# A change to a kernel

A Trainium2 kernel in raw Bass. Each change is traced through the code before it is run; then its result is given, and at the end why.

## The inputs

From the reference program:

~~~python
kernel_name = 'mk_gnn_resnorm_d1_gnn_r32_53ad30'
_drawn_inputs = setup_inputs
def setup_inputs(seed: int=0):
    np.random.seed(seed)
    _w = jnp.asarray
    def _rec_inputs():
        import jax
        import jax.numpy as jnp
        _gk = jax.random.key(seed)
        x = -0.0005121 + 1.001 * jax.random.normal(jax.random.fold_in(_gk, 1), (3125, 64), jnp.float32)
        _s = jax.random.randint(jax.random.fold_in(_gk, 2), (25000,), 0, 3125, jnp.int32)
        _d = jax.random.randint(jax.random.fold_in(_gk, 3), (25000,), 0, 3125, jnp.int32)
        _loop = jnp.arange(3125, dtype=jnp.int32)
        src = jnp.concatenate([_s, _d, _loop])
        dst = jnp.concatenate([_d, _s, _loop])
        _o = jnp.argsort(dst, stable=True)
        src = src[_o]
        dst = dst[_o]
        edge_weight1 = 0.000614103 + 0.999867 * jax.random.normal(jax.random.fold_in(_gk, 12), (53125, 1), jnp.float32)
        return (x, src, dst, edge_weight1)
    x, src, dst, edge_weight1 = _rec_inputs()
    def _L0_gnn_setup():
        import jax, jax.numpy as jnp
        import numpy as np
        N_NODES = 50000
        N_EDGES = 25000
        IN_C, HID_C, OUT_C = (64, 128, 64)
        def _mp_layer(x, src, dst, edge_attr, W, b):
            n = x.shape[0]
            loops = jnp.arange(n, dtype=src.dtype)
            src2 = jnp.concatenate([src, loops])
            dst2 = jnp.concatenate([dst, loops])
            ea2 = jnp.concatenate([edge_attr, jnp.zeros((n, edge_attr.shape[1]), dtype=edge_attr.dtype)], axis=0)
            x_i = x[dst2]
            x_j = x[src2]
            msg = jnp.concatenate([x_i, x_j, ea2], axis=1) @ W + b
            agg = jax.ops.segment_sum(msg, dst2, num_segments=n)
            return jax.nn.relu(agg)
        key = jax.random.key(seed)
        k = jax.random.split(key, 8)
        x = jax.random.normal(k[0], (N_NODES, IN_C), dtype=jnp.float32)
        edge_index = jax.random.randint(k[1], (2, N_EDGES), 0, N_NODES, dtype=jnp.int64)
        edge_attr = jax.random.normal(k[2], (N_EDGES, 1), dtype=jnp.float32)
        s1 = 1.0 / np.sqrt(2 * IN_C + 1)
        s2 = 1.0 / np.sqrt(2 * HID_C + 1)
        W1 = jax.random.uniform(k[3], (2 * IN_C + 1, HID_C), jnp.float32, -s1, s1)
        b1 = jax.random.uniform(k[4], (HID_C,), jnp.float32, -s1, s1)
        W2 = jax.random.uniform(k[5], (2 * HID_C + 1, OUT_C), jnp.float32, -s2, s2)
        b2 = jax.random.uniform(k[6], (OUT_C,), jnp.float32, -s2, s2)
        return {'x': x, 'edge_index': edge_index, 'edge_attr': edge_attr, 'W1': W1, 'b1': b1, 'W2': W2, 'b2': b2}
    _L0_gnn_all = _L0_gnn_setup()
    _L0_gnn_in = {k: v for k, v in _L0_gnn_all.items() if k in ('W1', 'b1', 'W2', 'b2')}
    del _L0_gnn_all
    return {'x': x, 'src': src, 'dst': dst, 'edge_weight1': edge_weight1, 'L0_gnn_W1': _L0_gnn_in['W1'], 'L0_gnn_b1': _L0_gnn_in['b1'], 'L0_gnn_W2': _L0_gnn_in['W2'], 'L0_gnn_b2': _L0_gnn_in['b2']}
def setup_inputs(seed=0):
    import zlib
    import numpy as np
    out = dict(_drawn_inputs(seed))
    spreads = {}
    factors = {}
    for name, (base, spread) in spreads.items():
        noise = np.random.default_rng([zlib.crc32(name.encode()), seed]).standard_normal(out[name].shape)
        drawn = base * np.exp(spread * noise) if base else spread * noise
        out[name] = jnp.asarray(drawn.astype(out[name].dtype))
    for name, factor in factors.items():
        out[name] = (out[name] * factor).astype(out[name].dtype)
    return out
~~~

## The kernel

This version passes the check below. Parts that the changes do not touch are left out, as marked.

~~~python
import concourse.bass as bass
from concourse import mybir
from contextlib import ExitStack
FP32 = mybir.dt.float32
BF16 = mybir.dt.bfloat16
I32 = mybir.dt.int32
ALU = mybir.AluOpType
ACT = mybir.ActivationFunctionType
AX = mybir.AxisListType
N = 3125
C = 64
HID = 128
Q = 125
G = N // Q
EPS = 1e-5
SLOTS = 128
WD = 5
# ... lines 18 to 24 stand in the diff
KW = 26
ROUND = 12582912.0
BATCHES = ((0, 6), (6, 12), (12, 18), (18, 23), (23, 25))
def gnn(nc, x, dst, edges, edge_attr, W1, b1, W2, b2, out, E):
    EC = E // Q
    BG = max(b - a for a, b in BATCHES)
    with ExitStack() as ctx:
        def sb(name, shape, dt):
            return ctx.enter_context(nc.sbuf_tensor(name, shape, dt))
        def pb(name, shape, dt):
# ... lines 35 to 41 stand in the diff
        w2c = sb("w2c", [HID, 2 * C], FP32)
        bw2 = sb("bw2", [2, C], FP32)
        ident = sb("ident", [128, 128], FP32)
        iota2 = sb("iota2", [128, SLOTS, 2], BF16)
        thr = sb("thr", [Q, J], FP32)
        ones = sb("ones", [Q, EC], BF16)
        x_nat = sb("x_nat", [Q, G, C], FP32)
        base = sb("base", [Q, G, C], FP32)
        stats = sb("stats", [Q, G, 2], FP32)
        adj = sb("adj", [128, G * G * Q + 1], BF16)
        adj4 = adj[:, 0:G * G * Q].rearrange("p (g h e) -> p g h e", g=G, h=G)
        free = [G * G * Q]
        def tail(shape, dt):
            n = 1
            for s in shape[1:]:
                n *= s
            n *= 2 if dt in (FP32, I32) else 1
            free[0] -= n + n % 2
            ap = adj[0:shape[0], free[0] - free[0] % 2:free[0] - free[0] % 2 + n]
            free[0] -= free[0] % 2
            if dt is not BF16:
                ap = ap.bitcast(dt)
# ... lines 64 to 75 stand in the diff
        off_idx = tail([Q, J], I32)
# ... lines 77 to 83 stand in the diff
        w_f = tail([Q, J, SLOTS], FP32)
        p_f = tail([Q, J, SLOTS], FP32)
        m_f = tail([Q, J, SLOTS], FP32)
        key_f = tail([Q, J, SLOTS], FP32)
        se_w = tail([Q, J, WD], FP32)
        se_junk = tail([Q, J * WD, SLOTS], BF16)
        assert free[0] >= 13 * G * Q
        keyl = sb("keyl", [128, G, KW], BF16)
# ... lines 92 to 100 stand in the diff
        vt = sb("vt", [2, Q], FP32)
# ... lines 102 to 120 stand in the diff
        def bank2(g):
            return pset[(g // 2) % 3][:, g % 2, 0:PW]
        MW = C + 2
        BANK_GROUPS = 512 // MW
        NBANK = -(-G // BANK_GROUPS)
        gz_dram = nc.dram_tensor("gz_scratch", [N, C], FP32, kind="Internal").ap()
        deg_sum = sb("deg_sum", [Q, 1], FP32)
        ones_f = sb("ones_f", [Q, 1], FP32)
        flag = sb("flag", [1, 1], I32)
        free[0] = G * G * Q
        g_edges = tail([Q, EC, 2], I32)
        g_attr = tail([Q, EC], FP32)
# ... lines 133 to 142 left out
        ge = tail([Q, G, C], FP32)
# ... lines 144 to 150 left out
        flag_ready = sem("flag_ready")
        g_sems = {n: sem("g_" + n) for n in (
            "loaded", "consts", "idx_ready", "attr_ready0", "attr_ready1", "gathered0", "gathered1",
            "oh_ready0", "oh_ready1", "chunk_done0", "chunk_done1", "dst_ready", "acc_done", "sum_ready",
# ... lines 155 to 170 stand in the diff
        sampm_ready = sem("sampm_ready")
        rowidx_ready = sem("rowidx_ready")
        off_ready = sem("off_ready")
        key_ready = sem("key_ready")
        keyt_done = sem("keyt_done")
        keys_ready = sem("keys_ready")
        xs_act = sem("xs_act")
        xs_dve = sem("xs_dve")
        se_ready = sem("se_ready")
# ... lines 180 to 182 left out
        evac = [sem(f"evac{s}") for s in range(4)]
        acc_done = sem("acc_done")
# ... lines 185 to 191 left out
        zs_ready = sem("zs_ready")
        z3_ready = sem("z3_ready")
        base_ready = sem("base_ready")
        pch = sem("pool_chain")
        acc2_done = sem("acc2_done")
# ... lines 197 to 245 stand in the diff
            gp.iota(thr[:, :], [[Q * WD, J]], base=0, channel_multiplier=WD,
                    allow_small_or_imprecise_dtypes=True).then_inc(consts, 1)
            gp.wait_ge(consts, 2)
            gp.affine_select(out=ident[:, :], in_=ident[:, :], compare_op=ALU.not_equal, fill=1.0,
                             base=0, pattern=[[-1, 128]], channel_multiplier=1).then_inc(consts, 1)
            gp.memset(ones[:, :], 1.0).then_inc(consts, 1)
            gp.memset(ones_f[:, :], 1.0)
            gp.iota(iota2[:, :, :], [[1, SLOTS], [0, 2]], base=0, channel_multiplier=0,
                    allow_small_or_imprecise_dtypes=True).then_inc(consts, 1)
            gp.memset(keyl[:, :, SINGLE + 1:SINGLE + 2], 0.0).then_inc(consts, 1)
# ... lines 256 to 273 stand in the diff
                gp.wait_ge(acc_read, h + 1)
                if h >= 1:
                    gp.wait_ge(t_ready, h)
# ... lines 277 to 296 stand in the diff
            gp.wait_ge(o_out[1], 16 * (len(BATCHES) // 2))
            missed = gp.value_load(flag[0:1, 0:1], min_val=0, max_val=1)
            with gp.If(missed):
                gp.memset(g_free[:, 0:1], 0.0).then_inc(g_sems["base_ready"], 1)
                gp.memset(g_free[:, 1:2], 0.0).then_inc(g_sems["z_stored"], 16)
                gp.memset(g_zero[:, :], 0.0).then_inc(g_sems["consts"], 1)
                gp.memset(g_msg[:, C + 1:C + 2], 1.0).then_inc(g_sems["consts"], 1)
                gp.iota(g_iota[:, :], [[1, N]], base=0, channel_multiplier=0,
                        allow_small_or_imprecise_dtypes=True).then_inc(g_sems["consts"], 1)
                gp.wait_ge(g_sems["loaded"], 32)
                for layer, table in ((0, x), (1, gz_dram)):
                    if layer:
                        gp.wait_ge(g_sems["z_stored"], 16 * (G + 1))
# ... lines 310 to 320 left out
                              .then_inc(g_sems["base_ready"], 1)
        @block.vector
        def _(dve):
            chain = [0]
            def link(ins):
                chain[0] += 1
                ins.then_inc(dch, 1)
                dve.wait_ge(dch, chain[0])
            dve.wait_ge(samp_in, 16)
            dve.tensor_copy(samp_b, samp.broadcast_to([Q, Q])).then_inc(sampb_ready, 1)
# ... lines 331 to 367 stand in the diff
                if g >= 1:
                    dve.wait_ge(built[s], g)
                    if s == 0:
                        dve.wait_ge(built[3], g)
                for oh, key, width in ((ohl, keyl, SLOTS), (ohr, keyr, G * WD)):
                    ins = dve.tensor_tensor(
                        out=oh[s][:, :, :, :],
                        in0=iota2[:, 0:width, :].unsqueeze(1).broadcast_to([128, n, width, 2]),
                        in1=key[:, g, k0:k0 + 2 * n].rearrange("p (q o k) -> p q o k", o=1, k=2)
# ... lines 377 to 405 stand in the diff
            def flink(ins):
                fc[0] += 1
                ins.then_inc(fch, 1)
                dve.wait_ge(fch, fc[0])
# ... lines 410 to 416 stand in the diff
                    dve.wait_ge(acc2_done, g + 1)
                    dve.tensor_reduce(f_o[:, g - a, :], bank2(g)[0:Q, :].rearrange("p (t c) -> p c t", t=3),
                                      AX.X, ALU.add).then_inc(acc2_read, 1)
                dve.wait_ge(acc2_read, b)
                if i == 0:
                    dve.wait_ge(base_ready, G)
                flink(dve.tensor_tensor(p, o, base[:, a:b, :], ALU.add))
# ... lines 424 to 432 stand in the diff
                flink(dve.tensor_tensor(o, p, bc(f_l), ALU.subtract))
                for k in range(n):
                    ins = dve.bn_stats(f_bn[:, k, :], o[:, k, :])
                flink(ins)
# ... lines 437 to 449 stand in the diff
                       .then_inc(flag_ready, 1)
            dve.wait_ge(flag_ready, 1)
            dve.wait_ge(o_out[0], 16 * ((len(BATCHES) + 1) // 2))
            dve.wait_ge(o_out[1], 16 * (len(BATCHES) // 2))
            missed = dve.value_load(flag[0:1, 0:1], min_val=0, max_val=1)
            with dve.If(missed):
                chain = [0]
                def link(ins):
                    chain[0] += 1
                    ins.then_inc(g_sems["fin"], 1)
                    dve.wait_ge(g_sems["fin"], chain[0])
                dve.wait_ge(g_sems["consts"], 3)
                dve.wait_ge(g_sems["loaded"], 32)
# ... lines 463 to 469 left out
                    dve.wait_ge(g_sems["acc_done"], layer + 1)
# ... lines 471 to 478 left out
                            dve.wait_ge(g_sems["base_ready"], g + 1)
# ... lines 480 to 487 left out
                            dve.wait_ge(g_sems["zs_ready"], g + 1)
                            dve.scalar_tensor_tensor(out=t1[:, :], in0=dense[0:Q, C:2 * C], scalar=g_v[:, 0:1],
                                                     in1=zs[:, 0:C], op0=ALU.mult, op1=ALU.add).then_inc(g_sems["t1_ready"], 1)
                dve.wait_ge(g_sems["base_ready"], G + 1)
# ... lines 492 to 505 left out
                link(dve.tensor_reduce(gs[:, :], ge[:, :, :], AX.X, ALU.add))
                dve.wait_ge(g_sems["fin_act"], 4)
                link(dve.reciprocal(gm[:, :], gw[:, :]))
# ... lines 509 to 526 stand in the diff
                    w0 = SINGLE * WD
                    act.activation(adj4[:, g, :, w0:w0 + WD],
                                   dense[:, 0:G * WD].rearrange("p (h e) -> p h e", h=G), ACT.Copy)\
                       .then_inc(evac[3], 1)
# ... lines 531 to 535 left out
            for g in range(-1, G + 1):
# ... lines 537 to 547 left out
                if h >= 0:
                    act.wait_ge(h_ready, h + 1)
# ... lines 550 to 570 stand in the diff
            missed = act.value_load(flag[0:1, 0:1], min_val=0, max_val=1)
            with act.If(missed):
                with act.Fori(0, G) as g:
# ... lines 574 to 579 left out
                    act.wait_ge(g_sems["base_ready"], g + 1)
                    act.wait_ge(g_sems["z_stored"], 16 * (g + 1))
                    act.activation(zs[:, :], dense[0:Q, 0:3 * C], ACT.Copy).then_inc(g_sems["zs_ready"], 1)
                act.wait_ge(g_sems["fin"], 4)
                act.activation(ge[:, :, :], go[:, :, :], ACT.Exp).then_inc(g_sems["fin_act"], 1)
                act.wait_ge(g_sems["fin"], 5)
                act.activation(gw[:, :], gs[:, :], ACT.Ln).then_inc(g_sems["fin_act"], 1)
                act.wait_ge(g_sems["fin"], 10)
                act.activation(ge[:, :, :], go[:, :, :], ACT.Square).then_inc(g_sems["fin_act"], 1)
                act.wait_ge(g_sems["fin"], 11)
                act.activation(gw[:, :], gs[:, :], ACT.Sqrt, scale=1.0 / C, bias=EPS).then_inc(g_sems["fin_act"], 1)
        @block.tensor
        def _(pe):
            pe.wait_ge(consts, 3)
# ... lines 594 to 607 stand in the diff
                pe.wait_ge(oh_ready[s], g + 1)
                for i in range(8):
                    ins = pe.matmul(
                        pset[s][:, i // 4, 0:4 * WD * G].rearrange("p (h e) -> p h e", h=G)[:, :, i % 4 * WD:(i % 4 + 1) * WD],
                        ohl[s][:, i // 2, :, i % 2], ohr[s][:, i // 2, :, i % 2], start=True, stop=True)
                ins.then_inc(built[s], 1)
            def build_single(g):
                pe.wait_ge(oh_ready[0], g + 1)
                if g >= 3:
# ... lines 617 to 634 stand in the diff
                if g == 0:
                    pe.wait_ge(xs_dve, 2)
                    pe.wait_ge(w_in, 16 * 8)
                if b:
                    build_single(g + 1)
# ... lines 640 to 647 stand in the diff
                        pe.wait_ge(zs_ready, h)
                    pe.transpose(dense[:, 0:Q], u[:, :], ident[0:Q, 0:Q])
                    pe.transpose(dense[0:2, Q:2 * Q], stats[:, h, :], ident[0:Q, 0:Q]).then_inc(t_ready, 1)
                if b:
# ... lines 652 to 677 stand in the diff
                    pe.matmul(dense[0:1, 0:1], deg_sum[:, :], ones_f[:, :], start=True, stop=True).then_inc(degs_ready, 1)
            pe.wait_ge(flag_ready, 1)
            pe.wait_ge(o_out[0], 16 * ((len(BATCHES) + 1) // 2))
            pe.wait_ge(o_out[1], 16 * (len(BATCHES) // 2))
            missed = pe.value_load(flag[0:1, 0:1], min_val=0, max_val=1)
            with pe.If(missed):
                pe.wait_ge(g_sems["consts"], 3)
                for layer in range(2):
# ... lines 686 to 699 left out
                    for b in range(NBANK):
                        ins = pe.matmul(g_acc[b][:, :], g_zero[:, 0:128], g_zero[:, :], start=False, stop=True)
                    ins.then_inc(g_sems["acc_done"], 1)
                    if layer == 0:
                        with pe.Fori(0, G) as g:
                            pe.wait_ge(g_sems["u_ready"], 2 * g + 2)
                            pe.transpose(dense[:, 0:Q], u[:, :], ident[0:Q, 0:Q])
                            pe.transpose(dense[0:2, Q:2 * Q], g_v[:, :], ident[0:Q, 0:Q]).then_inc(g_sems["t_ready"], 1)
                            pe.wait_ge(g_sems["ut_ready"], g + 1)
                            pe.matmul(dense[:, 256:256 + Q], w1c[:, :], ut[:, :], start=True, stop=False)
                            pe.matmul(dense[:, 256:256 + Q], bw1[:, :], vt[:, :], start=False, stop=True).then_inc(g_sems["h_ready"], 1)
# ... lines 711 to 716 stand in the diff
    from concourse import mybir as _mybir
    from concourse.bass_utils import run_bass_kernel_spmd as _run
    nc = _bacc.Bacc("TRN2", target_bir_lowering=False, num_devices=1)
    E = src.shape[0]
    arrays, args = {}, []
    edges = _np.stack([_np.asarray(src), _np.asarray(dst)], axis=1)
    edges = _np.concatenate([edges, _np.full((128, 2), N, edges.dtype)], axis=0)
# ... lines 724 to 734 left out
~~~

## The check

Each version is built for the chip and then run in the instruction-level simulator with its race detector on. The run must end, and the outputs must be finite and agree with the reference within bounds. A version can fail by a data race, a semaphore race, a deadlock, NaN or inf, wrong values, a read of memory that it has not written, or a refusal by the build. The simulator fills memory that was never written with NaN and refuses most reads of bytes that still belong to an earlier tile.

## Change 1, to the kernel above

~~~diff
--- before.py
+++ after.py
@@ -18,7 +18,6 @@
 K = N // WD
 KG = Q // WD
 J = K // Q
-LO = N // G
 PW = 3 * C
 SETS = ((0, 8, 0), (9, 8, 10), (17, 8, 18))
 SINGLE = 8
@@ -35,7 +34,6 @@
             return ctx.enter_context(nc.psum_tensor(name, shape, dt))
         def sem(name):
             return ctx.enter_context(nc.semaphore(name))
-        z3_dram = nc.dram_tensor("z3_scratch", [N, PW], BF16, kind="Internal").ap()
         se_dram = nc.dram_tensor("se_scratch", [N], FP32, kind="Internal").ap()
         w1c = sb("w1c", [128, HID], FP32)
         bw1 = sb("bw1", [2, HID], FP32)
@@ -64,12 +62,10 @@
             if len(shape) == 3:
                 ap = ap.rearrange("p (a b) -> p a b", a=shape[1])
             return ap
-        x_lo = tail([LO, G, C], FP32)
-        x_rest = tail([LO, G, C], FP32)
-        x_rest2 = tail([LO, G, C], FP32)
+        x_rest = tail([Q, G, C], FP32)
         samp = tail([Q, 1], I32)
         samp_b = tail([Q, Q], FP32)
-        junk = tail([Q, EC], BF16)
+        junk = tail([Q, J, EC], BF16)
         cnt1 = tail([Q, J], FP32)
         cnt2 = tail([Q, J], FP32)
         row_idx = tail([Q, J], I32)
@@ -77,7 +73,7 @@
         rows = tail([Q, J, EC], I32)
         pairs = tail([Q, J, 2 * SLOTS], I32)
         attrs = tail([Q, J, SLOTS], FP32)
-        lo_q = tail([Q, J, SLOTS], FP32)
+        hi_q = tail([Q, J, SLOTS], FP32)
         lo_f = tail([Q, J, SLOTS], FP32)
         hi_f = tail([Q, J, SLOTS], FP32)
         d_f = tail([Q, J, SLOTS], FP32)
@@ -92,9 +88,9 @@
         keyr = sb("keyr", [128, G, KW], BF16)
         ohl = [sb(f"ohl{s}", [128, 5 if s == 0 else 4, SLOTS, 2], BF16) for s in range(3)]
         ohr = [sb(f"ohr{s}", [128, 5 if s == 0 else 4, G * WD, 2], BF16) for s in range(3)]
-        parts = sb("parts", [LO, G * (PW + 1)], BF16)
-        x3 = parts[:, :].rearrange("p (h c) -> p h c", h=G)
-        z3 = parts[:, 0:G * PW].rearrange("p (h c) -> p h c", h=G)
+        x3_flat = sb("x3", [Q, G * (PW + 1) + 1], BF16)
+        x3 = x3_flat[:, 0:G * (PW + 1)].rearrange("p (g c) -> p g c", g=G)
+        z3 = sb("z3", [Q, G, PW], BF16)
         s_sum = sb("s_sum", [Q, C], FP32)
         u = sb("u", [Q, 2 * C], FP32)
         ut = sb("ut", [2 * C, Q], FP32)
@@ -102,19 +98,30 @@
         ht = sb("ht", [HID, Q], FP32)
         zs = sb("zs", [Q, 3 * C], FP32)
         zr = sb("zr", [Q, C], FP32)
-        zp = sb("zp", [Q, PW], BF16)
         t1 = sb("t1", [Q, C], FP32)
         t2 = sb("t2", [Q, C], FP32)
-        f_o = sb("f_o", [Q, BG, C], FP32)
-        f_p = sb("f_p", [Q, BG, C], FP32)
-        f_e = sb("f_e", [Q, BG, C], FP32)
-        f_v = sb("f_v", [Q, 2, BG, C], FP32)
-        f_m = sb("f_m", [Q, BG], FP32)
-        f_s = sb("f_s", [Q, BG], FP32)
-        f_l = sb("f_l", [Q, BG], FP32)
-        f_bn = sb("f_bn", [Q, BG, 6], FP32)
-        f_mv = sb("f_mv", [Q, BG, 2], FP32)
-        f_r = sb("f_r", [Q, BG], FP32)
+        used = [0]
+        def late(shape):
+            n = 2
+            for d in shape[1:]:
+                n *= d
+            ap = x3_flat[:, used[0]:used[0] + n].bitcast(FP32)
+            used[0] += n
+            if len(shape) == 3:
+                ap = ap.rearrange("p (a b) -> p a b", a=shape[1])
+            return ap
+        f_o = late([Q, BG, C])
+        f_p = late([Q, BG, C])
+        f_e = late([Q, BG, C])
+        f_v = [late([Q, BG, C]) for _ in range(2)]
+        f_m = late([Q, BG])
+        f_s = late([Q, BG])
+        f_l = late([Q, BG])
+        f_bn = late([Q, BG, 6])
+        f_mv = late([Q, BG, 2])
+        f_r = late([Q, BG])
+        f_g = late([Q, BG])
+        assert used[0] <= G * (PW + 1)
         pset = [pb(f"pset{s}", [128, 2, 512], FP32) for s in range(3)]
         acc = pb("acc", [128, 512], FP32)
         dense = pb("dense", [128, 512], FP32)
@@ -155,16 +162,13 @@
             "u_ready", "t_ready", "ut_ready", "h_ready", "ht_ready", "zp_ready", "zs_ready", "t1_ready",
             "base_ready", "z_stored", "fin", "fin_act", "out_stored")}
         samp_in = sem("samp_in")
-        xlo_in = sem("xlo_in")
         w_in = sem("w_in")
         xnat_in = sem("xnat_in")
         rows_in = [sem(f"rows_in{j}") for j in range(J)]
         pairs_in = [sem(f"pairs_in{j}") for j in range(J)]
         attrs_in = [sem(f"attrs_in{j}") for j in range(J)]
-        se_out = sem("se_out")
-        se_in = sem("se_in")
-        z_out = sem("z_out")
-        z_in = sem("z_in")
+        se_out = [sem(f"se_out{j}") for j in range(J)]
+        se_in = [sem(f"se_in{j}") for j in range(J)]
         o_out = [sem("o_out0"), sem("o_out1")]
         consts = sem("consts")
         sampb_ready = sem("sampb_ready")
@@ -197,49 +201,8 @@
         acc2_read = sem("acc2_read")
         fch = sem("final_chain")
         fact = sem("final_act")
+        at = {}
         block = ctx.enter_context(nc.Block())
-        @block.sync
-        def _(sp):
-            with nc.allow_non_contiguous_dma(reason="one target per partition"):
-                sp.dma_start(samp, dst[:, 0:1]).then_inc(samp_in, 16)
-            sp.dma_start(x_lo, x.rearrange("(p h) c -> p h c", p=LO)).then_inc(xlo_in, 16)
-            sp.dma_start(w1c[0:C, :], W1[C:2 * C, :]).then_inc(w_in, 16)
-            sp.dma_start(w1c[C:2 * C, :], W1[0:C, :]).then_inc(w_in, 16)
-            sp.dma_start(bw1[0:1, :], b1.rearrange("(a n) -> a n", a=1)).then_inc(w_in, 16)
-            sp.dma_start(bw1[1:2, :], W1[2 * C:2 * C + 1, :]).then_inc(w_in, 16)
-            sp.dma_start(w2c[:, 0:C], W2[HID:2 * HID, :]).then_inc(w_in, 16)
-            sp.dma_start(w2c[:, C:2 * C], W2[0:HID, :]).then_inc(w_in, 16)
-            sp.dma_start(bw2[0:1, :], b2.rearrange("(a n) -> a n", a=1)).then_inc(w_in, 16)
-            sp.dma_start(bw2[1:2, :], W2[2 * HID:2 * HID + 1, :]).then_inc(w_in, 16)
-            sp.dma_start(x_nat[:, :, :], x.rearrange("(g q) c -> q g c", q=Q)).then_inc(xnat_in, 16)
-            sp.wait_ge(se_ready, J * WD)
-            with nc.allow_non_contiguous_dma(reason="one number per node"):
-                sp.dma_start(se_dram.rearrange("(j p r) -> p j r", p=Q, r=WD), se_w).then_inc(se_out, 16)
-                sp.wait_ge(se_out, 16)
-                sp.dma_start(stats[:, :, 1], se_dram.rearrange("(g q) -> q g", q=Q)).then_inc(se_in, 16)
-            for h in range(G):
-                sp.wait_ge(z3_ready, h + 1)
-                sp.dma_start(z3_dram[h * Q:(h + 1) * Q, :], zp[:, :]).then_inc(z_out, 16)
-            sp.wait_ge(z_out, 16 * G)
-            sp.wait_ge(acc_done, G)
-            sp.dma_start(z3, z3_dram.rearrange("(p h) c -> p h c", p=LO)).then_inc(z_in, 16)
-            for i, (a, b) in enumerate(BATCHES):
-                sp.wait_ge(fch, 11 * (i + 1))
-                sp.dma_start(out[a * Q:b * Q, :].rearrange("(g q) c -> q g c", q=Q),
-                             f_v[:, i % 2, 0:b - a, :]).then_inc(o_out[i % 2], 16)
-            sp.wait_ge(flag_ready, 1)
-            sp.wait_ge(o_out[0], 16 * ((len(BATCHES) + 1) // 2))
-            sp.wait_ge(o_out[1], 16 * (len(BATCHES) // 2))
-            missed = sp.value_load(flag[0:1, 0:1], min_val=0, max_val=1)
-            with sp.If(missed):
-                sp.dma_start(g_edges[:, :, :], edges[0:E, :].rearrange("(p j) t -> p j t", p=Q)).then_inc(g_sems["loaded"], 16)
-                sp.dma_start(g_attr[:, :], edge_attr[0:E, 0].rearrange("(p j) -> p j", p=Q)).then_inc(g_sems["loaded"], 16)
-                with sp.Fori(0, G) as g:
-                    sp.wait_ge(g_sems["zs_ready"], g + 1)
-                    sp.dma_start(gz_dram[bass.ds(g * Q, Q), :], zs[:, 0:C]).then_inc(g_sems["z_stored"], 16)
-                sp.wait_ge(g_sems["fin"], 13)
-                sp.dma_start(out.rearrange("(g q) c -> q g c", q=Q), ge[:, :, :]).then_inc(g_sems["out_stored"], 16)
-                sp.wait_ge(g_sems["out_stored"], 16)
         @block.gpsimd
         def _(gp):
             gp.memset(ident[:, :], 0.0).then_inc(consts, 1)
@@ -256,18 +219,26 @@
             gp.memset(keyr[:, :, SINGLE + 1:SINGLE + 2], 0.0).then_inc(consts, 1)
             gp.memset(x3[:, :, PW:PW + 1], 1.0).then_inc(consts, 1)
             gp.wait_ge(rowidx_ready, 1)
-            for j in range(J):
+            def gather_rows(j):
                 gp.indirect_dma_start(rows[:, j, :], None, dst,
                                       bass.IndirectOffsetOnAxis(row_idx[:, j:j + 1], 0)).then_inc(rows_in[j], 16)
-            for j in range(J):
+            def gather_edges(j):
                 gp.wait_ge(off_ready, j + 1)
                 gp.indirect_dma_start(pairs[:, j, :], None, edges,
                                       bass.IndirectOffsetOnAxis(off_idx[:, j:j + 1], 0)).then_inc(pairs_in[j], 16)
-            for j in range(J):
+            def gather_attrs(j):
                 gp.indirect_dma_start(attrs[:, j, :], None, edge_attr,
                                       bass.IndirectOffsetOnAxis(off_idx[:, j:j + 1], 0)).then_inc(attrs_in[j], 16)
+            for j in range(4):
+                gather_rows(j)
+            gather_edges(0)
+            gather_rows(4)
+            gather_attrs(0)
+            for j in range(1, J):
+                gather_edges(j)
+            for j in range(1, J):
+                gather_attrs(j)
             gp.wait_ge(xnat_in, 16)
-            gp.wait_ge(se_in, 16)
             n = 0
             for h in range(G):
                 deg = stats[:, h, 0:1]
@@ -277,20 +248,18 @@
                 gp.tensor_tensor(u[:, 0:C], s_sum[:, :], x_nat[:, h, :], ALU.add)
                 gp.tensor_scalar(u[:, C:2 * C], x_nat[:, h, :], deg, None, ALU.mult).then_inc(u_ready, 1)
                 gp.wait_ge(zs_ready, h + 1)
-                if h >= 1:
-                    gp.wait_ge(z_out, 16 * h)
-                gp.tensor_copy(zp[:, 0:C], zs[:, 0:C]).then_inc(pch, 1)
+                gp.tensor_copy(z3[:, h, 0:C], zs[:, 0:C]).then_inc(pch, 1)
                 gp.tensor_scalar(t1[:, :], zs[:, C:2 * C], deg, None, ALU.mult).then_inc(pch, 1)
                 gp.wait_ge(pch, n + 1)
-                gp.tensor_tensor(zr[:, :], zs[:, 0:C], zp[:, 0:C], ALU.subtract).then_inc(pch, 1)
+                gp.tensor_tensor(zr[:, :], zs[:, 0:C], z3[:, h, 0:C], ALU.subtract).then_inc(pch, 1)
                 gp.wait_ge(pch, n + 2)
                 gp.tensor_tensor(t2[:, :], t1[:, :], zs[:, 0:C], ALU.add).then_inc(pch, 1)
                 gp.wait_ge(pch, n + 3)
-                gp.tensor_copy(zp[:, C:2 * C], zr[:, :]).then_inc(pch, 1)
+                gp.tensor_copy(z3[:, h, C:2 * C], zr[:, :]).then_inc(pch, 1)
+                gp.wait_ge(pch, n + 5)
+                gp.tensor_tensor(z3[:, h, 2 * C:3 * C], zr[:, :], z3[:, h, C:2 * C], ALU.subtract).then_inc(z3_ready, 1)
                 gp.wait_ge(pch, n + 4)
                 gp.tensor_tensor(base[:, h, :], t2[:, :], zs[:, 2 * C:3 * C], ALU.add).then_inc(base_ready, 1)
-                gp.wait_ge(pch, n + 5)
-                gp.tensor_tensor(zp[:, 2 * C:3 * C], zr[:, :], zp[:, C:2 * C], ALU.subtract).then_inc(z3_ready, 1)
                 n += 5
             gp.wait_ge(flag_ready, 1)
             gp.wait_ge(o_out[0], 16 * ((len(BATCHES) + 1) // 2))
@@ -331,37 +300,44 @@
             dve.wait_ge(sampm_ready, 1)
             dve.wait_ge(consts, 4)
             for j in range(J):
-                ins = dve.scalar_tensor_tensor(out=junk[:, 0:Q], in0=acc[0:Q, 0:Q], scalar=thr[:, j:j + 1],
+                ins = dve.scalar_tensor_tensor(out=junk[:, j, 0:Q], in0=acc[0:Q, 0:Q], scalar=thr[:, j:j + 1],
                                                in1=ones[:, 0:Q], op0=ALU.is_lt, op1=ALU.mult,
                                                accum_out=cnt1[:, j:j + 1])
-                link(ins)
+            link(ins)
             dve.tensor_scalar(row_idx, cnt1, -1.0, 0.0, ALU.add, ALU.max).then_inc(rowidx_ready, 1)
-            dve.wait_ge(xs_act, 1)
-            dve.tensor_tensor(x_rest, x_lo, x3[:, :, 0:C], ALU.subtract).then_inc(xs_dve, 1)
+            dve.wait_ge(rowidx_ready, 1)
             for j in range(J):
                 dve.wait_ge(rows_in[j], 16)
-                link(dve.scalar_tensor_tensor(out=junk[:, :], in0=rows[:, j, :], scalar=thr[:, j:j + 1],
+                link(dve.scalar_tensor_tensor(out=junk[:, j, :], in0=rows[:, j, :], scalar=thr[:, j:j + 1],
                                               in1=ones[:, :], op0=ALU.is_lt, op1=ALU.mult,
                                               accum_out=cnt2[:, j:j + 1]))
                 dve.scalar_tensor_tensor(out=off_idx[:, j:j + 1], in0=row_idx[:, j:j + 1], scalar=float(EC),
                                          in1=cnt2[:, j:j + 1], op0=ALU.mult, op1=ALU.add).then_inc(off_ready, 1)
-            dve.wait_ge(xs_act, 2)
-            dve.tensor_tensor(x3[:, :, 2 * C:PW], x_rest, x3[:, :, C:2 * C], ALU.subtract).then_inc(xs_dve, 1)
-            for j in range(J):
-                dve.wait_ge(pairs_in[j], 16)
-                pv = pairs[:, j, :].rearrange("p (s t) -> p s t", t=2)
-                srcs, dsts = pv[:, :, 0], pv[:, :, 1]
-                dve.tensor_scalar(d_f[:, j, :], dsts, thr[:, j:j + 1], None, ALU.subtract)
-                link(dve.tensor_scalar(lo_q[:, j, :], srcs, 1.0 / G, 0.5 / G - 0.5, ALU.mult, ALU.add))
-                link(dve.tensor_scalar(lo_f[:, j, :], lo_q[:, j, :], ROUND, ROUND, ALU.add, ALU.subtract))
-                dve.scalar_tensor_tensor(out=w_f[:, j, :], in0=d_f[:, j, :], scalar=-float(WD - 1), in1=d_f[:, j, :],
-                                         op0=ALU.add, op1=ALU.mult)
-                link(dve.scalar_tensor_tensor(out=hi_f[:, j, :], in0=lo_f[:, j, :], scalar=-float(G), in1=srcs,
-                                              op0=ALU.mult, op1=ALU.add))
-                dve.tensor_scalar(p_f[:, j, :], w_f[:, j, :], 0.0, 8192.0, ALU.is_gt, ALU.mult)
-                link(dve.scalar_tensor_tensor(out=m_f[:, j, :], in0=hi_f[:, j, :], scalar=float(WD), in1=d_f[:, j, :],
-                                              op0=ALU.mult, op1=ALU.add))
-                dve.tensor_tensor(key_f[:, j, :], m_f[:, j, :], p_f[:, j, :], ALU.add).then_inc(key_ready, 1)
+                if j == 0:
+                    dve.wait_ge(xs_act, 1)
+                    dve.tensor_tensor(x_rest, x_nat[:, :, :], x3[:, :, 0:C], ALU.subtract).then_inc(xs_dve, 1)
+            def keys(a, b):
+                for j in range(a, b):
+                    dve.wait_ge(pairs_in[j], 16)
+                    ins = dve.tensor_scalar(d_f[:, j, :], pairs[:, j, 1::2], thr[:, j:j + 1], None, ALU.subtract)
+                srcs = pairs[:, a:b, 0::2]
+                dve.tensor_scalar(hi_q[:, a:b, :], srcs, 1.0 / Q, 0.5 / Q - 0.5, ALU.mult, ALU.add)
+                link(ins)
+                link(dve.scalar_tensor_tensor(out=w_f[:, a:b, :], in0=d_f[:, a:b, :], scalar=-float(WD - 1),
+                                              in1=d_f[:, a:b, :], op0=ALU.add, op1=ALU.mult))
+                link(dve.tensor_scalar(hi_f[:, a:b, :], hi_q[:, a:b, :], ROUND, ROUND, ALU.add, ALU.subtract))
+                dve.tensor_scalar(p_f[:, a:b, :], w_f[:, a:b, :], 0.0, 8192.0, ALU.is_gt, ALU.mult)
+                link(dve.scalar_tensor_tensor(out=m_f[:, a:b, :], in0=hi_f[:, a:b, :], scalar=float(WD),
+                                              in1=d_f[:, a:b, :], op0=ALU.mult, op1=ALU.add))
+                dve.scalar_tensor_tensor(out=lo_f[:, a:b, :], in0=hi_f[:, a:b, :], scalar=-float(Q), in1=srcs,
+                                         op0=ALU.mult, op1=ALU.add)
+                dve.tensor_tensor(key_f[:, a:b, :], m_f[:, a:b, :], p_f[:, a:b, :], ALU.add).then_inc(key_ready, 1)
+            def attr_sums(j):
+                dve.wait_ge(attrs_in[j], 16)
+                for r in range(WD):
+                    dve.scalar_tensor_tensor(out=se_junk[:, j * WD + r, :], in0=d_f[:, j, :], scalar=float(r),
+                                             in1=attrs[:, j, :], op0=ALU.is_equal, op1=ALU.mult,
+                                             accum_out=se_w[:, j, r:r + 1]).then_inc(se_ready, 1)
             def onehots(g, s):
                 w0, n, k0 = SETS[s]
                 n = (n + 1) // 2 + (s == 0)
@@ -377,29 +353,32 @@
                         .broadcast_to([128, n, width, 2]),
                         op=ALU.is_equal)
                 ins.then_inc(oh_ready[s], 1)
-            for g in range(2):
-                if g == 0:
-                    dve.wait_ge(keys_ready, 1)
-                    dve.wait_ge(consts, 8)
-                for s in range(3):
-                    onehots(g, s)
-            for j in range(J):
-                dve.wait_ge(attrs_in[j], 16)
-                for r in range(WD):
-                    dve.scalar_tensor_tensor(out=se_junk[:, j * WD + r, :], in0=d_f[:, j, :], scalar=float(r),
-                                             in1=attrs[:, j, :], op0=ALU.is_equal, op1=ALU.mult,
-                                             accum_out=se_w[:, j, r:r + 1]).then_inc(se_ready, 1)
+            keys(0, 1)
+            dve.wait_ge(xs_act, 2)
+            dve.tensor_tensor(x3[:, :, 2 * C:PW], x_rest, x3[:, :, C:2 * C], ALU.subtract).then_inc(xs_dve, 1)
+            dve.wait_ge(consts, 8)
+            dve.wait_ge(keys_ready, 1)
+            for s in range(3):
+                onehots(0, s)
+            attr_sums(0)
+            for s in range(3):
+                onehots(1, s)
+            keys(1, J)
+            for s in range(3):
+                onehots(2, s)
             for h in range(G):
                 dve.wait_ge(acc_done, h + 1)
                 if h >= 1:
                     dve.wait_ge(u_ready, h)
                 dve.tensor_reduce(s_sum[:, :], acc[0:Q, 0:PW].rearrange("p (t c) -> p c t", t=3), AX.X, ALU.add)
                 dve.tensor_scalar(stats[:, h, 0:1], acc[0:Q, PW:PW + 1], 1.0, None, ALU.add).then_inc(acc_read, 1)
-                if h + 2 < G:
-                    if (h + 2) % 5 == 0:
-                        dve.wait_ge(keys_ready, (h + 2) // 5 + 1)
+                if h + 3 < G:
+                    if h + 3 == 5:
+                        dve.wait_ge(keys_ready, 2)
                     for s in range(3):
-                        onehots(h + 2, s)
+                        onehots(h + 3, s)
+                if h + 1 < J:
+                    attr_sums(h + 1)
             dve.wait_ge(acc_read, G)
             dve.tensor_reduce(deg_sum[:, :], stats[:, :, 0], AX.X, ALU.add).then_inc(deg_ready, 1)
             fc = [0]
@@ -410,7 +389,7 @@
             na = 0
             for i, (a, b) in enumerate(BATCHES):
                 n = b - a
-                o, p, e, vv = f_o[:, 0:n, :], f_p[:, 0:n, :], f_e[:, 0:n, :], f_v[:, i % 2, 0:n, :]
+                o, p, e, vv = f_o[:, 0:n, :], f_p[:, 0:n, :], f_e[:, 0:n, :], f_v[i % 2][:, 0:n, :]
                 def bc(t):
                     return t[:, 0:n].unsqueeze(2).broadcast_to([Q, n, C])
                 for g in range(a, b):
@@ -424,9 +403,11 @@
                 flink(dve.tensor_scalar(p, p, 0.0, None, ALU.max))
                 flink(dve.tensor_reduce(f_m[:, 0:n], p, AX.X, ALU.max))
                 flink(dve.tensor_tensor(o, p, bc(f_m), ALU.subtract))
+                at["shifted", i] = fc[0]
+                flink(dve.tensor_tensor(p, o, x_nat[:, a:b, :], ALU.add))
                 dve.wait_ge(fact, na + 1)
                 flink(dve.tensor_reduce(f_s[:, 0:n], e, AX.X, ALU.add))
-                flink(dve.tensor_tensor(p, o, x_nat[:, a:b, :], ALU.add))
+                at["sums", i] = fc[0]
                 dve.wait_ge(fact, na + 2)
                 if i >= 2:
                     dve.wait_ge(o_out[i % 2], 16 * (i // 2))
@@ -437,13 +418,19 @@
                 for k in range(n):
                     ins = dve.bn_aggr(f_mv[:, k, :], f_bn[:, k, :])
                 flink(ins)
-                dve.wait_ge(fact, na + 3)
-                flink(dve.reciprocal(f_r[:, 0:n], f_s[:, 0:n]))
+                flink(dve.tensor_scalar(f_s[:, 0:n], f_mv[:, 0:n, 1], EPS, None, ALU.add))
+                at["variance", i] = fc[0]
+                dve.wait_ge(fact, na + 4)
+                flink(dve.tensor_tensor(f_m[:, 0:n], f_l[:, 0:n], f_l[:, 0:n], ALU.mult))
+                flink(dve.tensor_tensor(f_m[:, 0:n], f_m[:, 0:n], f_s[:, 0:n], ALU.mult))
+                flink(dve.tensor_scalar(f_m[:, 0:n], f_m[:, 0:n], -0.5, 1.5, ALU.mult, ALU.add))
+                flink(dve.tensor_tensor(f_r[:, 0:n], f_m[:, 0:n], f_l[:, 0:n], ALU.mult))
                 for k in range(n):
                     ins = dve.tensor_scalar(vv[:, k, :], o[:, k, :], f_mv[:, k, 0:1], f_r[:, k:k + 1],
                                             ALU.subtract, ALU.mult)
                 flink(ins)
-                na += 3
+                at["stored", i] = fc[0]
+                na += 4
                 if i == 1:
                     dve.wait_ge(degs_ready, 1)
                     dve.tensor_scalar(flag[:, :], dense[0:1, 0:1], float(E + N), None, ALU.not_equal)\
@@ -509,18 +496,19 @@
                 link(dve.tensor_tensor(ge[:, :, :], go[:, :, :], bc(gm), ALU.mult))
         @block.scalar
         def _(act):
-            act.wait_ge(xlo_in, 16)
-            act.activation(x3[:, :, 0:C], x_lo, ACT.Copy).then_inc(xs_act, 1)
+            act.preload_act_table_set("natural_log_exp_and_others")
+            act.wait_ge(xnat_in, 16)
+            act.activation(x3[:, :, 0:C], x_nat[:, :, :], ACT.Copy).then_inc(xs_act, 1)
             act.wait_ge(xs_dve, 1)
             act.activation(x3[:, :, C:2 * C], x_rest, ACT.Copy).then_inc(xs_act, 1)
-            for j in range(J):
-                bank = (acc, dense)[j % 2]
-                act.wait_ge(keyt_done, j + 1)
-                for t, key in enumerate((keyl, keyr)):
-                    src = bank[:, t * Q:(t + 1) * Q].rearrange("p (g k) -> p g k", g=5)
-                    act.activation(key[:, 5 * j:5 * j + 5, 0:9], src[:, :, 0:9], ACT.Copy)
-                    ins = act.activation(key[:, 5 * j:5 * j + 5, 10:26], src[:, :, 9:25], ACT.Copy)
+            def copy_keys(g0, n, lo_bank, key_bank):
+                for key, bank in ((keyl, lo_bank), (keyr, key_bank)):
+                    src = bank.rearrange("p (g k) -> p g k", g=n)
+                    act.activation(key[:, g0:g0 + n, 0:9], src[:, :, 0:9], ACT.Copy)
+                    ins = act.activation(key[:, g0:g0 + n, 10:26], src[:, :, 9:25], ACT.Copy)
                 ins.then_inc(keys_ready, 1)
+            act.wait_ge(keyt_done, 1)
+            copy_keys(0, 5, acc[:, 0:Q], acc[:, Q:2 * Q])
             def evacuate(g, s):
                 act.wait_ge(built[s], g + 1)
                 if s == 3:
@@ -550,21 +538,26 @@
                     act.activation(ht[:, :], dense[:, 256:256 + Q], ACT.Relu).then_inc(ht_ready, 1)
                 if b:
                     evacuate(g + 1, 2)
+                if g == -1:
+                    act.wait_ge(keyt_done, 2)
+                    copy_keys(5, G - 5, acc[:, 0:4 * Q], dense[:, 0:4 * Q])
                 if h >= 0:
                     act.wait_ge(zp_ready, h + 1)
                     if h >= 1:
-                        act.wait_ge(z3_ready, h)
+                        act.wait_ge(base_ready, h)
                     act.activation(zs[:, :], dense[0:Q, 0:3 * C], ACT.Copy).then_inc(zs_ready, 1)
-            per = 0
+            na = 0
             for i, (a, b) in enumerate(BATCHES):
                 n = b - a
-                act.wait_ge(fch, per + 4)
+                act.wait_ge(fch, at["shifted", i])
                 act.activation(f_e[:, 0:n, :], f_o[:, 0:n, :], ACT.Exp).then_inc(fact, 1)
-                act.wait_ge(fch, per + 5)
+                act.wait_ge(fch, at["sums", i])
                 act.activation(f_l[:, 0:n], f_s[:, 0:n], ACT.Ln).then_inc(fact, 1)
-                act.wait_ge(fch, per + 9)
-                act.activation(f_s[:, 0:n], f_mv[:, 0:n, 1], ACT.Sqrt, bias=EPS).then_inc(fact, 1)
-                per += 11
+                act.wait_ge(fch, at["variance", i])
+                act.activation(f_g[:, 0:n], f_s[:, 0:n], ACT.Ln).then_inc(fact, 1)
+                act.wait_ge(fact, na + 3)
+                act.activation(f_l[:, 0:n], f_g[:, 0:n], ACT.Exp, scale=-0.5).then_inc(fact, 1)
+                na += 4
             act.wait_ge(flag_ready, 1)
             act.wait_ge(o_out[0], 16 * ((len(BATCHES) + 1) // 2))
             act.wait_ge(o_out[1], 16 * (len(BATCHES) // 2))
@@ -594,14 +587,9 @@
             pe.wait_ge(sampb_ready, 1)
             pe.matmul(acc[0:Q, 0:Q], samp_b, ident[0:Q, 0:Q], start=True, stop=True).then_inc(sampm_ready, 1)
             pe.wait_ge(rowidx_ready, 1)
-            for j in range(J):
-                bank = (acc, dense)[j % 2]
-                pe.wait_ge(key_ready, j + 1)
-                if j >= 2:
-                    pe.wait_ge(keys_ready, j - 1)
-                pe.transpose(bank[:, 0:Q], lo_f[:, j, :], ident[0:Q, 0:Q])
-                pe.transpose(bank[:, Q:2 * Q], key_f[:, j, :], ident[0:Q, 0:Q]).then_inc(keyt_done, 1)
-            pe.wait_ge(keys_ready, J)
+            pe.wait_ge(key_ready, 1)
+            pe.transpose(acc[:, 0:Q], lo_f[:, 0, :], ident[0:Q, 0:Q])
+            pe.transpose(acc[:, Q:2 * Q], key_f[:, 0, :], ident[0:Q, 0:Q]).then_inc(keyt_done, 1)
             def build(g, s):
                 if g >= 1:
                     pe.wait_ge(evac[s], g)
@@ -617,18 +605,27 @@
                     pe.wait_ge(zs_ready, g - 2)
                 elif g >= 1:
                     pe.wait_ge(evac[3], g)
+                    pe.wait_ge(keys_ready, 2)
                 pe.matmul(dense[:, 0:G * WD], ohl[0][:, 4, :, 0], ohr[0][:, 4, :, 0], start=True, stop=True)\
                   .then_inc(built[3], 1)
             def layer1(g, h0, h1):
                 if h0 == 0:
                     pe.wait_ge(evac[2], g + 1)
+                    if g == 0:
+                        pe.wait_ge(keys_ready, 2)
                     if g >= 1:
                         pe.wait_ge(acc_read, g)
                 for h in range(h0, h1):
-                    ins = pe.matmul(acc[0:Q, 0:PW + 1], adj4[0:LO, g, h, :], x3[:, h, :],
+                    ins = pe.matmul(acc[0:Q, 0:PW + 1], adj4[0:Q, g, h, :], x3[:, h, :],
                                     start=(h == 0), stop=(h == G - 1))
                 if h1 == G:
                     ins.then_inc(acc_done, 1)
+            def layer2(g, h0, h1):
+                for h in range(h0, h1):
+                    ins = pe.matmul(bank2(g)[0:Q, :], adj4[0:Q, g, h, :], z3[:, h, :],
+                                    start=(h == 0), stop=(h == G - 1))
+                if h1 == G:
+                    ins.then_inc(acc2_done, 1)
             for g in range(-1, G + 1):
                 h = g - 1
                 b, l, d = g + 1 < G, 0 <= g < G, h >= 0
@@ -640,8 +637,13 @@
                     build(g + 1, 0)
                 if l:
                     layer1(g, 0, 8)
+                if g == G:
+                    pe.wait_ge(z3_ready, 8)
+                    layer2(0, 0, 8)
                 if d:
                     pe.wait_ge(u_ready, h + 1)
+                    if h % 5 == 0:
+                        pe.wait_ge(se_in[h // 5], 16)
                     if h + 2 < G:
                         pe.wait_ge(evac[3], h + 3)
                     else:
@@ -652,26 +654,39 @@
                     build(g + 1, 1)
                 if l:
                     layer1(g, 8, 16)
+                if g == G:
+                    pe.wait_ge(z3_ready, 16)
+                    layer2(0, 8, 16)
                 if d:
                     pe.wait_ge(ut_ready, h + 1)
                     pe.matmul(dense[:, 256:256 + Q], w1c[:, :], ut[:, :], start=True, stop=False)
                     pe.matmul(dense[:, 256:256 + Q], bw1[:, :], vt[:, :], start=False, stop=True).then_inc(h_ready, 1)
                 if b:
                     build(g + 1, 2)
+                if g == -1:
+                    pe.wait_ge(key_ready, 2)
+                    pe.wait_ge(evac[3], 1)
+                    for j in range(1, J):
+                        pe.transpose(acc[:, (j - 1) * Q:j * Q], lo_f[:, j, :], ident[0:Q, 0:Q])
+                        ins = pe.transpose(dense[:, (j - 1) * Q:j * Q], key_f[:, j, :], ident[0:Q, 0:Q])
+                    ins.then_inc(keyt_done, 1)
                 if l:
                     layer1(g, 16, G)
+                if g == G:
+                    pe.wait_ge(z3_ready, G - 2)
+                    layer2(0, 16, G - 2)
                 if d:
                     pe.wait_ge(ht_ready, h + 1)
                     pe.matmul(dense[0:Q, 0:2 * C], ht[:, :], w2c[:, :], start=True, stop=True)
                     pe.matmul(dense[0:Q, 2 * C:3 * C], vt[:, :], bw2[:, :], start=True, stop=True).then_inc(zp_ready, 1)
-            pe.wait_ge(z_in, 16)
-            for g in range(G):
+            layer2(1, 0, G - 2)
+            pe.wait_ge(z3_ready, G)
+            layer2(0, G - 2, G)
+            layer2(1, G - 2, G)
+            for g in range(2, G):
                 if g >= 6:
                     pe.wait_ge(acc2_read, g - 5)
-                for h in range(G):
-                    ins = pe.matmul(bank2(g)[0:Q, :], adj4[0:LO, g, h, :], z3[:, h, :],
-                                    start=(h == 0), stop=(h == G - 1))
-                ins.then_inc(acc2_done, 1)
+                layer2(g, 0, G)
                 if g == BATCHES[0][1]:
                     pe.wait_ge(deg_ready, 1)
                     pe.wait_ge(zs_ready, G)
@@ -711,6 +726,45 @@
                             pe.wait_ge(g_sems["ht_ready"], g + 1)
                             pe.matmul(dense[0:Q, 0:2 * C], ht[:, :], w2c[:, :], start=True, stop=True)
                             pe.matmul(dense[0:Q, 2 * C:3 * C], vt[:, :], bw2[:, :], start=True, stop=True).then_inc(g_sems["zp_ready"], 1)
+        @block.sync
+        def _(sp):
+            with nc.allow_non_contiguous_dma(reason="one target per partition"):
+                sp.dma_start(samp, dst[:, 0:1]).then_inc(samp_in, 16)
+            sp.dma_start(x_nat[:, :, :], x.rearrange("(g q) c -> q g c", q=Q)).then_inc(xnat_in, 16)
+            sp.dma_start(w1c[0:C, :], W1[C:2 * C, :]).then_inc(w_in, 16)
+            sp.dma_start(w1c[C:2 * C, :], W1[0:C, :]).then_inc(w_in, 16)
+            sp.dma_start(bw1[0:1, :], b1.rearrange("(a n) -> a n", a=1)).then_inc(w_in, 16)
+            sp.dma_start(bw1[1:2, :], W1[2 * C:2 * C + 1, :]).then_inc(w_in, 16)
+            sp.dma_start(w2c[:, 0:C], W2[HID:2 * HID, :]).then_inc(w_in, 16)
+            sp.dma_start(w2c[:, C:2 * C], W2[0:HID, :]).then_inc(w_in, 16)
+            sp.dma_start(bw2[0:1, :], b2.rearrange("(a n) -> a n", a=1)).then_inc(w_in, 16)
+            sp.dma_start(bw2[1:2, :], W2[2 * HID:2 * HID + 1, :]).then_inc(w_in, 16)
+            with nc.allow_non_contiguous_dma(reason="one number per node"):
+                for j in range(J):
+                    sp.wait_ge(se_ready, (j + 1) * WD)
+                    sp.dma_start(se_dram[j * Q * WD:(j + 1) * Q * WD].rearrange("(p r) -> p r", r=WD), se_w[:, j, :])\
+                      .then_inc(se_out[j], 16)
+                    sp.wait_ge(se_out[j], 16)
+                    sp.dma_start(stats[:, 5 * j:5 * j + 5, 1],
+                                 se_dram[j * Q * WD:(j + 1) * Q * WD].rearrange("(g q) -> q g", q=Q))\
+                      .then_inc(se_in[j], 16)
+            for i, (a, b) in enumerate(BATCHES):
+                sp.wait_ge(fch, at["stored", i])
+                sp.dma_start(out[a * Q:b * Q, :].rearrange("(g q) c -> q g c", q=Q),
+                             f_v[i % 2][:, 0:b - a, :]).then_inc(o_out[i % 2], 16)
+            sp.wait_ge(flag_ready, 1)
+            sp.wait_ge(o_out[0], 16 * ((len(BATCHES) + 1) // 2))
+            sp.wait_ge(o_out[1], 16 * (len(BATCHES) // 2))
+            missed = sp.value_load(flag[0:1, 0:1], min_val=0, max_val=1)
+            with sp.If(missed):
+                sp.dma_start(g_edges[:, :, :], edges[0:E, :].rearrange("(p j) t -> p j t", p=Q)).then_inc(g_sems["loaded"], 16)
+                sp.dma_start(g_attr[:, :], edge_attr[0:E, 0].rearrange("(p j) -> p j", p=Q)).then_inc(g_sems["loaded"], 16)
+                with sp.Fori(0, G) as g:
+                    sp.wait_ge(g_sems["zs_ready"], g + 1)
+                    sp.dma_start(gz_dram[bass.ds(g * Q, Q), :], zs[:, 0:C]).then_inc(g_sems["z_stored"], 16)
+                sp.wait_ge(g_sems["fin"], 13)
+                sp.dma_start(out.rearrange("(g q) c -> q g c", q=Q), ge[:, :, :]).then_inc(g_sems["out_stored"], 16)
+                sp.wait_ge(g_sems["out_stored"], 16)
 def kernel(x, src, dst, edge_weight1, L0_gnn_W1, L0_gnn_b1, L0_gnn_W2, L0_gnn_b2):
     import numpy as _np
     import concourse.bacc as _bacc
~~~

### Trace

1. Hunks in order.
- Constants: `LO` and `z3_dram` go.
- Tail: one `x_rest`, `junk` becomes `[Q, J, EC]`, `lo_q` becomes `hi_q`.
- `x3_flat` and `z3` replace `parts`; `zp` goes; the `f_*` buffers become `late` views of `x3_flat`; `f_g` is new.
- Semaphores: `se_out` and `se_in` become lists over J; `xlo_in`, `z_out` and `z_in` go. A dict `at` is added, and the sync block moves to the end.
- Pool: gathers reordered, `gp.wait_ge(se_in, 16)` removed, z parts written straight to `z3`.
- DVE: `keys(a, b)`, `attr_sums(j)`, one-hots three groups ahead, new final chain.
- ACT: `copy_keys`, table preload, Ln/Exp replace Sqrt.
- PE: key transposes split 1 + 4, `layer2` interleaved, per-block `se_in` waits.
- SP: the se round trip is split by j.

2. Sizes: E=53125, EC=425, K=625, J=5, G=25. In bf16 units the tail runs from 78125: `x_rest` 74924, `samp` 74922, `samp_b` 74672, `junk` 72546, four [Q,5] tiles to 72506, `rows` 68256, `pairs` 65696, `attrs` 64416, `hi_q` 63136, `lo_f` 61856, `hi_f` 60576, `d_f` 59296, `w_f` 58016, `p_f` 56736, `m_f` 55456, `key_f` 54176, `se_w` 54126, `se_junk` 50926. The assert `free[0] >= 13 * G * Q` (40625) holds. Late views use 5*768 + 5*12 + 72 + 24 = 3996 <= 4825, so that assert holds too.

3. SBUF space: growth is x3 9652 + z3 9600 against parts 9650, zp 384 and f buffers 7968, so about 1250 B. The visible tensors add to about 211760 B, of which `adj` is 156252; padding each to 32 B gives roughly 212030. The Trainium skill gives about 208 KiB usable (212992 B). It fits by under 1 KiB, although lines 133-150 are left out and may hold small tensors. No refusal follows from printed lines.

4. Node split: does `hi` round properly? For src=125k the quotient gives k-0.496, for 125k+124 it gives k+0.496; both round to k. `lo = src - 125*hi` is 0..124, and key `5*hi + d` is at most 124. Padding src 3125 gets 8192 added because its dst is outside the window (d=5 gives w=5>0). `x3[:, h]` is then node h*125+p, as `x_nat` is. Values agree.

5. DVE hazards in `keys`: the last `d_f` is linked before `w_f`; `hi_q` precedes the linked `w_f` before `hi_f` reads it; `hi_f` is linked before `m_f` and `lo_f`; `m_f` before `key_f`. DVE is strict FIFO by the skill's queue description, so the later link covers the earlier op. The `cnt1` columns end in one link, and `row_idx` is covered by `dve.wait_ge(rowidx_ready, 1)`. Closed.

6. Key transposes: j=0 uses `acc[:, 0:250]`. At g=-1, j=1..4 write `acc[:, 0:500]` and `dense[:, 0:500]`, each within one 512-column bank. Is the old `acc` content read? `oh_ready` for group 0 follows `dve.wait_ge(keys_ready, 1)`. The `dense` single is covered by `evac[3]` >= 1. Next users: `build_single(1)` and `layer1(0)` both wait `keys_ready` 2.

7. Deadlock, first trips: DVE does onehots 0, attr 0, onehots 1 (built>=1), keys 1..4, onehots 2 (built>=2). PE at g=-1 needs `key_ready` 2, which comes after onehots(1), which needs only builds of group 0 already issued. At g=0 PE builds group 1, then layer1(0). DVE h=0 asks for onehots(3), needing builds of group 2 at PE g=1; the second of those follows `u_ready` 1 and `se_in[0]`, supplied by `attr_sums(0)`, already issued. Middle, h=5: `se_in[1]` comes from `attr_sums(1)`, issued at h=0. Last, h=20: `se_in[4]` comes from `attr_sums(4)`, at h=3. No cycle. Pool gathers `rows[4]` after `off_ready` 1, which needs only rows 0.

8. z and layer2: `z3_ready` h+1 follows `pch` n+5, so all three parts are in. PE waits 8, 16, 23, 25 before those h. `zs` is rewritten after `base_ready` h, whose op is the last reader of `zs`. bank2(0) and bank2(1) are separate banks of `pset[0]`; layer1(24) has waited `evac[2]` 25, later on ACT than `evac[0]` of group 24. Late buffers over `x3` are first written after `acc2_done` 1, behind every layer1. Closed.

9. Final chain: `f_l` is reused for Exp only after `at["variance", i]`, past its reader; `f_s` is rewritten after `fact` na+2. Exp(-0.5 Ln v) plus a Newton step gives 1/sqrt. `at` is filled in the vector body, and its readers, scalar and sync, are defined later. `preload_act_table_set` has no printed definition.

10. Removed wait: who now orders the se DMA's read of `se_w` against the adjacency that reuses its bytes? `se_w` occupies 54126..54175. Group 17 of adj is 53125..56249, so `se_w` is h=8, e=1..50. Its j=4 part, 54166..54175, is e=41..50. ACT writes those in `evacuate(17, 3)` (e 40..44, `w0 = SINGLE * WD`) and `evacuate(17, 1)` (windows 9..16, e from 45).

11. The old kernel had `gp.wait_ge(se_in, 16)` ahead of the first `u_ready`, so every group beyond the first few was evacuated after the whole `se_w` read. Now the read `se_w[:, j, :]` increments `se_out[j]`; only SP waits that, then issues the `se_in[j]` DMA. The only other wait is PE's `if h % 5 == 0: pe.wait_ge(se_in[h // 5], 16)`. `se_in[4]` is waited at h=20 (g=21). Group 17 is built at g=16, where h=15, and evacuated on `built[s]` >= 18.

12. Could another path order it? `se_in[3]` at h=15 does not help: the j=4 read is a separate DMA, and the skill says DMAs are ordered only by their completion semaphores. DVE's `oh_ready` for group 17 follows `attr_sums(4)`, which orders the writer of `se_w`, not the DMA reader. The omitted ACT lines cannot wait on the se semaphores, since both became lists and those lines are unchanged. Even j=3 (e 31..40) is open: `build(17, 0)` precedes the h=15 wait. So ACT's write to `adj4[:, 17, 8, 41:51]` is unordered with the DMA's read. In time the read is issued near h=3 and would finish long before; the values would normally be right.

13. Other tail tiles: `rows`, `pairs`, `attrs` gathers are waited by DVE before its `oh_ready`; `lo_f`, `key_f` are read by PE itself; `x_rest` in groups 23-24 is read by ACT. All are ordered. `stats` column 1 is written before the h%5 wait.

14. Ranking: the one fault found is the unordered reuse of `se_w` by group 17. It depends on the detector judging by semaphores rather than simulated time. Tight space is a lesser risk. The forecast is a data race, with a fair chance of passing if timing separation suffices.

Verdict before the run: it fails with a data race (chance of passing: 42 in 100).

### Result

The version failed with a data race.

~~~text
RaceCondition: Single-core race (core 0)
WRITE(adj) without proper synchronization with prior op READ(adj) that updates se_out3 to 16, but this WRITE only waited on se_out3 >= 0. The prior op is SDMA packets on HWDGE queue of SP (qSPDynamicHW) engines 0,1,2,3,4 (#16 on engine 0).
Prior Instruction I-4610 :  SP DMACopy wait:S[se_ready]>=20 out=[dt.float32@se_scratch_set+1875:[[5, 125], [1, 5]]] in=[dt.float32@adj_set+27078:[[39063, 125], [1, 5]]] queue=qSPDynamicHW mode=Copy oob_is_err=True cce_op=AluOpType.bypass single_packet=False ant_dge_precooked=True  update:S[se_out3]+=16
Current Instruction I-1801 : ACT Activation wait:S[built3]>=18 out=[dt.bfloat16@adj_set+53165:[[78126, 128], [125, 25], [1, 5]]] in=[dt.float32@dense_set:[[512, 128], [1, 125]], 0, 1, 0] func=ActivationFunctionType.Copy  update:S[evac3]++1
~~~

## Trying a fix

Steps 10 to 12 found it. The prior read, `adj_set+27078` in float32, is bf16 54156, so `se_w[:, 3, :]`; the write starts at 53165, group 17 of `evacuate`, `s == 3`, on `built3` >= 18. Both name bf16 54165. `evacuate` must supply completed `se_out` reads.

~~~diff
--- before.py
+++ after.py
@@ -511,4 +511,7 @@
             copy_keys(0, 5, acc[:, 0:Q], acc[:, Q:2 * Q])
             def evacuate(g, s):
+                if g == 17:
+                    for j in range(J):
+                        act.wait_ge(se_out[j], 16)
                 act.wait_ge(built[s], g + 1)
                 if s == 3:
~~~

Every ACT write of group 17, the only group over `se_w`, now follows all five DMA reads, j=4 included. Each `se_out[j]` is raised once, to 16, so the waits are exact. No cycle arises: `attr_sums(4)` is issued at h=3, and SP needs nothing from group 17. No space is added. The remaining risk is a second fault in the final chain or the fallback that the first race hid; the recount of late buffers and banks found none. Chance of passing: 80 in 100.

The patched version passed the check.

The run confirms the cure under the check; the patched version was not run on a chip. The waits sit before every `evacuate` write of group 17. Those on `se_out[0]` to `se_out[2]` repeat order that PE's `se_in` waits already gave. The literal 17 ties the guard to the present layout of the tail. PE could instead wait for the remaining `se_in` before `build_single(17)`, which would also hold back the build.

## Why change 1 failed

The deciding rule, from the message, is that an engine's later write over bytes that a DMA reads must be ordered after that read's completion, here by having waited, directly or through a chain, until that read's own semaphore reached 16. Before the change, `gp.wait_ge(se_in, 16)` ahead of the first `u_ready` gave ACT that chain for the whole of `se_w`.

On a chip nothing orders the pair either: the DMA page gives only the completion semaphore. The read is issued many groups earlier, so whether a run would be harmed is unclear (not run).

The trace in hindsight. The forecast before the first run was right. Steps 10, 11 and 12 decided it and hold; steps 10 and 11 lead with j=4, while the message names j=3, which step 12 had also called open.

The result settles the doubt of step 14: simulated time does not excuse the pair. It also settles step 3's tight space and step 9's `preload_act_table_set`, since the program was built and ran. Step 7 says that at g=0 PE builds group 1 and then runs `layer1(0)`. The code alternates them: `layer1(g, 0, 8)` comes before `build(g + 1, 1)`. Its finding of no cycle still stands. Step 8's order of `evac[0]` before `evac[2]` on ACT rests on left-out lines. The patched version passed, so the check found no second fault behind the first.

To carry over. When one late wait on a DMA chain is split into waits per block, find every buffer whose bytes are reused after that DMA reads them, and check that the engine that overwrites them reaches, directly or through a chain, a wait that proves the read complete, most simply one on the read's own completion semaphore.
